# Graph layer: layer norm, edge messages, weighted neighbour sums, node update

A Trainium2 kernel in raw Bass, and a series of changes to it. Each change is traced through the code, then its result is given.

The kernel normalises node rows in chunks of 625 and turns them into per-node tables in DRAM, which Pool gathers by edge source in groups of 1024 edges. The Vector and Scalar engines share the layer norm and the elementwise work, the PE does the transposes and products, and sums per destination node are built with one-hot products in PSUM and added into `acc1` and `acc2`. A check on the indices sets `fast_i`, which picks between a fast path and a windowed one. Each engine has its own program, and only counted semaphores order them; Pool raises `consts_set` fifteen times for the constants it fills. Large buffers such as `stage`, `bld` and `nodes` are reused for different data in successive phases.

## The inputs

The reference program's inputs, by name, type and shape:

~~~text
x: float32 [6250, 64]
src: int32 [206250]
dst: int32 [206250]
edge_attr_64: float32 [206250, 64]
edge_weight: float32 [206250]
L0_gnn_W1: float32 [128, 64]
L0_gnn_b1: float32 [64]
L0_gnn_W2: float32 [64, 64]
L0_gnn_b2: float32 [64]
L0_gnn_U1: float32 [128, 64]
L0_gnn_c1: float32 [64]
L0_gnn_U2: float32 [64, 64]
L0_gnn_c2: float32 [64]
~~~

## The kernel

This version passes the check below. Parts that the changes do not touch are left out, as marked.

~~~python
from contextlib import ExitStack
import concourse.bass as bass
from concourse import mybir
ALU = mybir.AluOpType
ACT = mybir.ActivationFunctionType
F32 = mybir.dt.float32
I32 = mybir.dt.int32
BF16 = mybir.dt.bfloat16
F16 = mybir.dt.float16
AX_X = mybir.AxisListType.X
ds = bass.ds
P = 128
D = 64
T = 8
GE = P * T
W = 40
RING = 3
TWO = 2
NP = 125
BLK = 5
CN = NP * BLK
BC = BLK * D
WT = 6
PARTS = 3
FAR = -20000.0
ROUND = 12582912.0
SLACK = 31.0
STAGE = 4
SPLIT = 3
PIECES = 10
SLOTS = 4
ALONE = 6
def steps(eng, count, unroll, body):
    assert count % unroll == 0
    for slot in range(unroll):
        body(slot, slot)
    with eng.Fori(1, count // unroll) as turn:
        for slot in range(unroll):
            body(turn * unroll + slot, slot)
def piped(eng, count, unroll, stages, between=None, alone=None):
    assert count % unroll == 0
    longest = max(lag for lag, _ in stages)
    alone = alone or -(-max(longest, 1) // unroll) * unroll
    def step(c, s):
        for lag, body in stages:
            if not isinstance(c, int) or 0 <= c - lag < count:
                body(c - lag, (s - lag) % unroll)
# ... lines 48 to 56 left out
def unrolled(count, stages, at, between):
    for c in range(count + max(lag for lag, _ in stages)):
        if c == at:
            between()
        for lag, body in stages:
            if 0 <= c - lag < count:
                body(c - lag, (c - lag) % 2)
# ... lines 64 to 67 left out
    def step(c, s):
        for lag, body in stages:
            if not isinstance(c, int) or 0 <= c - lag < count:
                body(c - lag, (s - lag) % unroll)
# ... lines 72 to 78 left out
def wait_step(eng, sem, g, each=1):
    if not isinstance(g, int) or g >= 0:
        eng.wait_ge(sem, (g + 1) * each)
def wait_count(eng, sem, n):
    if n > 0:
        eng.wait_ge(sem, n)
def build(nc, x, src, dst, edge_attr, edge_weight, w1, b1, w2, b2, u1, c1, u2, c2, out):
    N = x.shape[0]
    E = src.shape[0]
    NB = N // NP
    CHUNKS = NB // BLK
    FULL = E // GE
    GROUPS = FULL + 1
    OVERLAP = FULL * GE - (E - GE)
    HALF = (GROUPS // 2 + 1, GROUPS // 2 - 1)
    BATCHES = GROUPS // 2
    TILES = GROUPS * T
    COLS = 2 * T * WT
    GC = T * WT
    ROW = NB * GC
    KEYS = NB * WT
    PARAMETERS = 9
    WINDOWS = -(-N // W)
# ... lines 102 to 104 left out
    SUMMED = [min(GROUPS, -int(-(CN * (c + 1) + SLACK) // per_group) + 1) for c in range(CHUNKS)]
    READY = [SUMMED[c] + 6 for c in range(CHUNKS)]
    def ready_for(b):
        return sum(READY[c] <= 2 * b + 2 for c in range(CHUNKS - 1))
    def direct_upto(b):
        return sum(ready_for(i) > 0 for i in range(b + 1))
    def pieces(b):
        low = ready_for(b)
        first = [(low, low + 1)] if low % 2 else []
        return first + [(c, c + 2) for c in range(low + low % 2, CHUNKS, 2)]
    FIRST_PIECE = [sum(len(pieces(i)) for i in range(b)) for b in range(BATCHES + 1)]
    LAST_BATCH = [(SUMMED[c] - 1) // 2 for c in range(CHUNKS)]
    table1 = nc.dram_tensor("table1", (N, D), F32, kind="Internal").ap()
    table2 = nc.dram_tensor("table2", (N, D), F32, kind="Internal").ap()
    adjacency = [nc.dram_tensor(f"adjacency{h}", (HALF[h], P, ROW), F32, kind="Internal").ap() for h in range(2)]
    partial = nc.dram_tensor("partial", (BATCHES, P, COLS), F32, kind="Internal").ap()
    with ExitStack() as ctx:
        def sb(name, shape, dt=F32):
            return ctx.enter_context(nc.sbuf_tensor(name, shape, dt))
        def psum(name, shape):
            return ctx.enter_context(nc.psum_tensor(name, shape, F32))
        def sem(name):
            return ctx.enter_context(nc.semaphore(name))
# ... lines 128 to 133 left out
        var = sb("var", [NP, NB])
        std = sb("std", [NP, NB])
        rstd = sb("rstd", [NP, NB])
        sq = sb("sq", [NP, 2, BC])
        nodes = sb("nodes", [P, 2 * N + W])
        hT = nodes[0:D + 1, 0:N]
        acc1 = nodes[0:D + 1, N:]
        acc2 = nodes[0:D, 0:N + W]
        t_stage = sb("t_stage", [D + 1, 2, CN])
        stage = sb("stage", [P, max(STAGE * ROW, 10 * GE)])
        tiles = stage[:, 0:STAGE * ROW].rearrange("p (s h c) -> p s h c", s=STAGE, h=NB)
        early = stage[:, 0:10 * GE].rearrange("g (k h e) -> g k h e", k=5, h=2)
        wgt_g = early[:, 0]
        dst_i = early[:, 1].bitcast(I32)
        rel_g = early[:, 1]
        src_i = early[:, 2].bitcast(I32)
        hi_g = early[:, 2]
        src_f = early[:, 3]
        key_g = early[:, 4]
        piece = stage[:, 0:PIECES * 4 * BLK * GC].rearrange("p (s w) -> p s w", s=PIECES)
# ... lines 154 to 179 left out
        hid = rings[:, 3 * TWO * T * D:].rearrange("p (s t f) -> p s t f", s=TWO, f=D + 1)
        rows = sb("rows", [P, RING, T, D])
        hot = sb("hot", [P, TWO, T, W])
        h_stage = hot[0:NP, :, :, :].rearrange("p s t w -> p (s t w)").rearrange("p (s f) -> p s f", s=2)
        key_now = sb("key_now", [P, T])
        QW = 2 * P
        KW = 2 * KEYS
        bld = sb("bld", [P, 2 * (QW + PARTS * QW + KW)])
        bld_bf = bld[:, :].bitcast(BF16)
        assert 2 * GROUPS * T <= 2 * (QW + PARTS * QW + KW) and PIECES * 4 * BLK * GC <= STAGE * ROW
        def quad(at, n):
            return bld_bf[:, 2 * at:2 * at + 4 * n].rearrange("p (e t) -> p e t", t=4)
        hot_eq = [quad(s * QW, P) for s in range(2)]
        hot_w = [[quad(2 * QW + s * (PARTS * QW + KW) + k * QW, P) for k in range(PARTS)] for s in range(2)]
        hot_key = [bld_bf[:, 2 * at:2 * at + 4 * KEYS].rearrange("p (t c) -> p t c", t=4)
                   for at in (2 * QW + PARTS * QW, 2 * QW + 2 * PARTS * QW + KW)]
        wgt = bld[:, 0:GROUPS * T].rearrange("p (g t) -> p g t", t=T)
        w_left = bld[:, GROUPS * T:2 * GROUPS * T].rearrange("p (g t) -> p g t", t=T)
        s_back = bld[:, 0:SLOTS * COLS].rearrange("p (s c) -> p s c", s=SLOTS)
# ... lines 199 to 225 left out
        add_bank = pair[2][0:D, 1, 0:2 * W]
        def wide(slot):
            return pair[slot][0:D, :, :].rearrange("f b n -> f (b n)")[:, 0:BLK * P].rearrange(
                "f (b n) -> f b n", n=P)
        def tall(slot):
            return pair[2][0:NP, slot, 0:BC]
# ... lines 232 to 333 left out
        def blocks(dram, c):
            return dram[ds(c * CN, CN), :].rearrange("(b p) f -> p b f", p=NP)
        def chunked(t, c):
            return t[:, ds(c * BC, BC)]
        def by_block(ap):
            return ap.rearrange("p (b f) -> p b f", f=D)
        def of_chunk(ap, c):
            return ap[:, ds(c * BLK, BLK)]
        def spread(ap, n):
            return ap.rearrange("p (b o) -> p b o", o=1).to_broadcast([ap.shape[0], ap.shape[1], n])
        def edge_row(place):
            return E - GE if isinstance(place, int) and place == 0 else (place - 1) * GE
        def first_of(h):
            return h * HALF[0]
        def gathered_wait(eng, g, slot, before):
            turns = -(-(before - slot) // RING) if before else 0
            if isinstance(g, int):
                eng.wait_ge(gathered[slot], (g // RING + 1 + turns) * 16 * T)
            else:
                eng.wait_ge(gathered[slot], ((g - slot) // RING + 1 + turns) * 16 * T)
        def kept_group(g):
            return (adjacency[0], g) if g < HALF[0] else (adjacency[1], g - HALF[0])
        def half_of(bank, i):
            return bank[i % 2 * D:(i % 2 + 1) * D, :]
        def load_x(eng, c):
            eng.dma_start(by_block(chunked(x_all, c)), blocks(x, c)).then_inc(x_loaded[c], 16)
        def load_groups(eng, tile, dram, loaded):
            split = (HALF[0] - 1) * GE
            for h, g0, n, start in ((0, 1, HALF[0] - 1, 0), (1, 0, HALF[1], split)):
                many = n // 16 * 16
                of = dram[start:start + n * GE].rearrange("(g e) -> g e", e=GE)
                eng.dma_start(tile[g0:g0 + many, h, :], of[0:many, :]).then_inc(loaded, 16)
                eng.dma_start(tile[g0 + many:g0 + n, h, :], of[many:n, :]).then_inc(loaded, 16)
            eng.dma_start(tile[0:1, 0, :], dram[E - GE:E].rearrange("(o e) -> o e", o=1)).then_inc(loaded, 16)
        block = ctx.enter_context(nc.Block())
        @block.sync
        def _(sp):
            for c in range(CHUNKS):
                load_x(sp, c)
            def load_ea(g, slot):
                wait_step(sp, ea_turned, g - TWO)
                rows_of = edge_attr[ds(edge_row(g), GE), :].rearrange("(t p) f -> p t f", p=P)
                sp.dma_start(ea_ring[:, slot, :].rearrange("p (t f) -> p t f", f=D),
                             rows_of).then_inc(ea_loaded[slot], 16)
            def store_t1(c, slot):
                wait_step(sp, t1_staged, c)
                sp.dma_start(blocks(table1, c), by_block(chunked(row_all, c))).then_inc(t1_stored[slot], 16)
            for c in range(CHUNKS):
                store_t1(c, c % 2)
            for s in range(2):
                sp.wait_ge(t1_stored[s], 16 * CHUNKS // 2)
            def store_adjacency(g):
                skip = ready_for(g // 2) * BLK * GC
                sp.wait_ge(tile_kept, (g + 1) * T)
                dram, at = kept_group(g)
                sp.dma_start(dram[at, :, skip:ROW], stage[:, g % STAGE * ROW + skip:(g % STAGE + 1) * ROW]
                             ).then_inc(adj_stored[g % STAGE], 16)
            def store_partial(b):
                n = direct_upto(b)
                sp.wait_ge(direct_kept, n)
                sp.dma_start(partial[b, :, :], s_stage[:, n % 2, :]).then_inc(s_stored[n % 2], 16)
            def load_partial(b):
                n = direct_upto(b) - 1
                if n >= SLOTS:
                    sp.wait_ge(piece_used, FIRST_PIECE[b - SLOTS + 1])
                sp.dma_start(s_back[:, n % SLOTS, :], partial[b, :, :]).then_inc(s_loaded[n % SLOTS], 16)
            def load_piece(b, n, low, high):
                slot = n % PIECES
                if n >= PIECES:
                    sp.wait_ge(piece_used, n - PIECES + 1)
                width = (high - low) * BLK * GC
                dram, at = kept_group(2 * b)
                sp.dma_start(piece[:, slot, 0:2 * width].rearrange("p (g w) -> p g w", g=2),
                             dram[at:at + 2, :, low * BLK * GC:high * BLK * GC].rearrange("g p w -> p g w")).then_inc(piece_loaded[slot], 16)
            def store_out(c, slot):
                wait_step(sp, out_staged, c)
                sp.dma_start(blocks(out, c), by_block(chunked(x_all, c))).then_inc(out_stored[slot], 16)
# ... lines 411 to 422 left out
            def fast_end():
                sp.wait_ge(direct_kept, direct_upto(BATCHES - 1))
                for s in range(STAGE):
                    sp.wait_ge(adj_stored[s], 16 * len(range(s, GROUPS, STAGE)))
                for s in range(2):
                    n = direct_upto(BATCHES - 1)
# ... lines 429 to 440 left out
            def store_t2(c, slot):
                wait_step(sp, h2_staged, c)
                sp.dma_start(blocks(table2, c), by_block(chunked(row_all, c))).then_inc(t2_stored[slot], 16)
# ... lines 444 to 458 left out
        def _(pool):
            pool.memset(eps[:, :], 1e-5).then_inc(consts_set, 1)
            pool.memset(ones[:, :], 1.0).then_inc(consts_set, 1)
            pool.memset(ident[:, :], 0.0).then_inc(pool_step, 1)
            pool.memset(w1b2[:, :], 0.0).then_inc(pool_step, 1)
            pool.wait_ge(pool_step, 2)
            pool.affine_select(out=ident[:, :], in_=ident[:, :], compare_op=ALU.not_equal, fill=1.0, base=0,
                               pattern=[[-1, P]], channel_multiplier=1).then_inc(consts_set, 1)
            pool.iota(iota[:, :], [[1, 2 * W]], base=0, channel_multiplier=0,
                      allow_small_or_imprecise_dtypes=True).then_inc(consts_set, 1)
            pool.memset(bad[:, :], 0.0).then_inc(consts_set, 1)
            pool.memset(t_stage[:, :, :], 1.0).then_inc(consts_set, 1)
            pool.dma_start(w1a[0:D, :], w1[0:D, :]).then_inc(w1_loaded, 16)
            pool.dma_start(w1a[D:D + 1, :], b1.rearrange("(o f) -> o f", o=1)).then_inc(w1_loaded, 16)
            for to, of in ((w1b2[0:D, 0:D], w1[D:2 * D, :]),
# ... lines 474 to 477 left out
                           (u2_s[D:D + 1, :], c2.rearrange("(o f) -> o f", o=1))):
                pool.dma_start(to, of).then_inc(par_loaded, 16)
            for t in (t_base, t_max, t_min):
                pool.memset(t[:, :, :], 0.0).then_inc(consts_set, 1)
            pool.memset(base[:, :], 0.0).then_inc(consts_set, 1)
            pool.iota(least[:, :], [[HALF[0], 2]], base=-1, channel_multiplier=1,
                      allow_small_or_imprecise_dtypes=True).then_inc(consts_set, 1)
            pool.memset(t_cols[:, :, :], FAR).then_inc(consts_set, 1)
            pool.iota(col_off[:, :, :], [[W, 2], [0, T], [1, WT]], base=0, channel_multiplier=0,
                      allow_small_or_imprecise_dtypes=True).then_inc(consts_set, 1)
            pool.wait_ge(consts_set, 13)
            pool.memset(hT[D:D + 1, :], 1.0).then_inc(ones_set, 1)
            pool.wait_ge(ones_set, 1)
            pool.memset(acc1[:, :], 0.0).then_inc(consts_set, 1)
            pool.memset(hid[:, :, :, D:D + 1], 1.0).then_inc(consts_set, 1)
            pool.iota(iota_key[:, :], [[1, KEYS]], base=0, channel_multiplier=0,
                      allow_small_or_imprecise_dtypes=True).then_inc(iotas_set, 1)
            pool.iota(iota_lo[:, :, :], [[1, P], [0, 4]], base=0, channel_multiplier=0,
                      allow_small_or_imprecise_dtypes=True).then_inc(iotas_set, 1)
            pool.wait_ge(src_loaded, 80)
            for h in range(2):
                n = HALF[h]
                pool.tensor_copy(src_f[0:n, h, :], src_i[0:n, h, :]).then_inc(src_made, 1)
            for h in range(2):
                n = HALF[h]
                pool.wait_ge(src_made, h + 1)
                pool.tensor_scalar(hi_g[0:n, h, :], src_f[0:n, h, :], (NP - 1) / 2.0, 1.0 / NP, ALU.subtract,
                                   ALU.mult).then_inc(hi_made, 1)
            for h in range(2):
                n = HALF[h]
                pool.wait_ge(hi_made, h + 1)
                pool.tensor_scalar(hi_g[0:n, h, :], hi_g[0:n, h, :], ROUND, None, ALU.add).then_inc(hi_made, 1)
            for h in range(2):
                n = HALF[h]
                pool.wait_ge(hi_made, h + 3)
                pool.tensor_scalar(hi_g[0:n, h, :], hi_g[0:n, h, :], -ROUND, None, ALU.add).then_inc(hi_made, 1)
            def gather(table, g, slot):
                for t in range(T):
                    pool.indirect_dma_start(
                        out=rows[:, slot, t, :], out_offset=None, in_=table,
                        in_offset=bass.IndirectOffsetOnAxis(ap=idx[:, g, t:t + 1], axis=0),
                    ).then_inc(gathered[slot], 16)
            def gather1(g):
                if g >= RING:
                    pool.wait_ge(pre_made, g - RING + 1)
                gather(table1, g, g % RING)
            def gather2(g):
                if g >= RING:
                    pool.wait_ge(group_done, GROUPS + g - RING + 1)
                gather(table2, g, g % RING)
            pool.wait_ge(consts_set, 15)
            pool.wait_ge(iotas_set, 2)
            pool.wait_ge(ones_set, 1)
            pool.wait_ge(kept_act, 4)
            for s in range(2):
                pool.wait_ge(t1_stored[s], 16 * CHUNKS // 2)
            for g in range(GROUPS):
                gather1(g)
            pool.wait_ge(pre_made, GROUPS)
            pool.wait_ge(fast_made, 2)
            fast = pool.value_load(fast_i[0:1, 0:1], min_val=0, max_val=1)
            with pool.If(fast > 0):
# ... lines 540 to 546 left out
        def _(act):
            def square(n):
                def body(c, slot):
                    wait_step(act, ln_cent, c + (n - 1) * CHUNKS)
                    act.activation(sq[:, slot, :], chunked(cent, c), ACT.Square).then_inc(ln_sq, 1)
                return body
            def root(n):
                def body(c, slot):
                    wait_step(act, ln_var, c + (n - 1) * CHUNKS)
                    act.activation(of_chunk(std, c), of_chunk(var, c), ACT.Sqrt, bias=eps[0:NP, :],
                                   scale=1.0 / D).then_inc(ln_std, 1)
                return body
            load_groups(act, src_i, src, src_loaded)
            load_groups(act, dst_i, dst, dst_loaded)
            load_groups(act, wgt_g, edge_weight, wgt_loaded)
            act.wait_ge(consts_set, 1)
            act.activation(fast_f[0:NP, :], eps[0:NP, :], ACT.Sqrt)
            def stage_hT(c, slot):
                wait_step(act, h_turned, c)
                act.copy(hT[0:D, ds(c * CN, CN)].rearrange("f (b n) -> f b n", n=NP),
                         wide(slot)[:, :, 0:NP]).then_inc(hT_staged, 1)
            def stage_t1(c, slot):
                wait_step(act, t1_made, c)
                act.copy(chunked(row_all, c), tall(slot)).then_inc(t1_staged, 1)
            def keep(j, to):
                h, q = j // 2 % 2, j % 2
                g0, n = first_of(h), HALF[h]
                act.wait_ge(table_turned, j + 1)
                act.copy(to[:, g0:g0 + n, 4 * q:4 * q + 4],
                         pair[3][:, j % 2, :].rearrange("p (t g) -> p g t", g=P)[:, 0:n, :]).then_inc(kept_act, 1)
            def keep_sources():
                for j in range(4):
                    keep(j, idx)
            unrolled(CHUNKS, ((1, root(1)), (0, square(1)), (2, stage_hT), (3, stage_t1)), 6, keep_sources)
            for j in range(4, 8):
                keep(j, lo)
            for j in range(8, 12):
                keep(j, wgt)
            act.wait_ge(base_turned, 2)
# ... lines 586 to 596 left out
            def keep_eaT(g, slot, bank):
                wait_step(act, ea_turned, g)
                wait_step(act, q_made, g - TWO)
                act.copy(eaT[:, slot, :, :].rearrange("p a e -> p (a e)"), bank).then_inc(eaT_kept, 1)
            def make_hid(g, slot):
                wait_step(act, pre_made, g)
                wait_step(act, group_done, g - TWO)
                act.activation(hid[:, slot, :, 0:D], pre[:, slot, :, :], ACT.Relu).then_inc(hid_made, 1)
            def keep_tile(g, t):
                i = g * T + t
                if t == 0 and g >= STAGE:
                    act.wait_ge(adj_stored[g % STAGE], 16 * (g // STAGE))
                    wait_count(act, direct_done, direct_upto((g - STAGE) // 2))
                act.wait_ge(tile_built, i + 1)
                act.copy(tiles[:, g % STAGE, :, t * WT:(t + 1) * WT],
                         build_bank[i % 3][:, 0:KEYS].rearrange("p (h w) -> p h w", w=WT)).then_inc(tile_kept, 1)
            def keep_partial(b):
                n = direct_upto(b)
                act.wait_ge(direct_done, n)
                if n > 2:
                    act.wait_ge(s_stored[n % 2], 16 * ((n - 1) // 2))
                act.copy(s_stage[:, n % 2, :], u_bank[0]).then_inc(direct_kept, 1)
            def relu_g(c, half):
                cols = (0, SPLIT * NP) if half == 0 else (SPLIT * NP, CN)
                act.wait_ge(g_made, 2 * c + half + 1)
                wait_count(act, up_made, c)
                act.activation(t_stage[0:D, 0, cols[0]:cols[1]], mid_bank[0:D, 0:cols[1] - cols[0]],
                               ACT.Relu).then_inc(g_staged, 1)
            def clear_sums(c):
                last = N + W if c == CHUNKS - 1 else (c + 1) * CN
                act.wait_ge(g_made, 2 * c + 2)
                act.activation(acc2[:, c * CN:last], ones[0:D, 0:1].to_broadcast([D, last - c * CN]), ACT.Copy,
                               scale=0.0).then_inc(acc2_cleared, 1)
# ... lines 630 to 657 left out
            def keep_u(b):
                act.wait_ge(piece_used, FIRST_PIECE[b + 1])
                if b == 0:
                    act.wait_ge(pads_cleared, 1)
                wait_count(act, u_turned, b - 1)
                act.copy(u_side[:, b % 2, :].rearrange("p (g c) -> p g c", g=2)[:, :, 0:GC],
                         u_bank[b % 2].rearrange("p (g c) -> p g c", g=2)).then_inc(u_kept, 1)
            def keep_turned(b):
                act.wait_ge(u_turned, b + 1)
                wait_count(act, f_made, b - 1)
                act.copy(u_turn[:, b % 2, :], turn_bank).then_inc(u_turn_kept, 1)
            def fast_end():
                for i in range(BATCHES + 1):
                    if i < BATCHES:
                        keep_u(i)
                    if i >= 1:
                        keep_turned(i - 1)
            def stage_g(c, slot):
                wait_step(act, g_made, c)
                wait_step(act, up_made, c - 2)
                act.activation(t_stage[0:D, slot, :].rearrange("f (b n) -> f b n", n=NP),
                               wide(slot)[:, :, 0:NP], ACT.Relu).then_inc(g_staged, 1)
            def stage_a(c, slot):
                wait_step(act, a_turned, c - 2)
                act.copy(t_stage[0:D, slot, :], acc2[:, ds(c * CN, CN)]).then_inc(a_staged, 1)
            def slow_eaT(g, slot):
                keep_eaT(g, slot, pair[slot][:, 0, :])
# ... lines 685 to 689 left out
            with act.Else():
                act.wait_ge(table_turned, 20)
                act.wait_ge(kept_dve, 8)
                in_turns(act, GROUPS, TWO, ((2, make_hid), (0, slow_eaT)), ALONE)
                piped(act, CHUNKS, 2, ((0, stage_g), (2, root(2)), (1, square(2))))
# ... lines 695 to 700 left out
        def _(pe):
            def hold():
                pe.sem_inc(pe_held, 1)
# ... lines 704 to 712 left out
            def turn_sources():
                for j in range(4):
                    pe.wait_ge(src_made, j // 2 + 1)
                    if j >= 2:
                        pe.wait_ge(kept_act, j - 1)
                    turn_half(j)
# ... lines 719 to 777 left out
            def turn_ea(g, slot, bank):
                pe.wait_ge(ea_loaded[slot], g // TWO * 16 + 16) if isinstance(g, int) else \
                    pe.wait_ge(ea_loaded[slot], (g - slot) // TWO * 16 + 16)
                for a in range(T // 2):
                    last = pe.transpose(bank[:, a * P:(a + 1) * P],
                                        ea_ring[:, slot, a * P:(a + 1) * P], ident[:, :])
                last.then_inc(ea_turned, 1)
            def make_q(g, slot, bank):
                wait_step(pe, eaT_kept, g)
                for a in range(T // 2):
                    last = pe.matmul(bank[:, a * P:(a + 1) * P], eaT[:, slot, a, :], w1b2[:, :],
                                     start=True, stop=True)
                last.then_inc(q_made, 1)
            def segment(out, lhs, slot, hot_slot, m):
                for t in range(T):
                    last = pe.matmul(out[0:m, 0:W], lhs[:, slot, t, 0:m], hot[:, hot_slot, t, :],
                                     start=(t == 0), stop=(t == T - 1))
                return last
            def sum_hid(g, slot):
                wait_step(pe, hot_made, g)
                wait_step(pe, hid_made, g)
                wait_step(pe, acc_added, g - 1)
                segment(sum_bank, hid, slot, slot, D + 1).then_inc(group_done, 1)
# ... lines 801 to 834 left out
            def make_up(c):
                pe.wait_ge(g_staged, 2 * c + 2)
                for b in range(BLK):
                    last = pe.matmul(mid_bank[0:NP, b * D:(b + 1) * D], t_stage[:, 0, b * NP:(b + 1) * NP],
                                     u2_s[:, :], start=True, stop=True)
                last.then_inc(up_made, 1)
# ... lines 841 to 870 left out
            def multiply(b):
# ... lines 872 to 878 left out
                for i, (low, high) in enumerate(pieces(b)):
                    n = FIRST_PIECE[b] + i
                    slot = n % PIECES
                    pe.wait_ge(piece_loaded[slot], 16 * (n // PIECES + 1))
                    if b == 0 and high == CHUNKS:
                        pe.wait_ge(h2_staged, CHUNKS)
# ... lines 885 to 890 left out
            def turn_u(b):
                pe.wait_ge(u_kept, b + 1)
                wait_count(pe, u_turn_kept, b)
                pe.matmul(turn_bank, u_side[:, b % 2, :], twice[:, :], start=True, stop=True).then_inc(u_turned, 1)
            def put(b):
                pe.wait_ge(u_turn_kept, b + 1)
                pe.wait_ge(place_made, b + 1)
                wait_count(pe, acc2_added, 2 * b)
                pe.matmul(add_bank, u_turn[:, b % 2, :], place_hot[:, b % 2, :], start=True,
                          stop=True).then_inc(f_made, 1)
            def turn_sums(c):
                pe.wait_ge(acc2_added, 2 * (LAST_BATCH[c] + 1))
# ... lines 903 to 920 left out
            def slow_turn(g, slot):
                wait_step(pe, eaT_kept, g - TWO)
                turn_ea(g, slot, pair[slot][:, 0, :])
            def slow_q(g, slot):
                wait_step(pe, pre_made, g - TWO)
                make_q(g, slot, pair[slot][:, 1, :])
# ... lines 927 to 933 left out
            def slow1(g, slot):
                wait_step(pe, hid_made, g)
                windows(lambda: segment(pair[3][:, 0, :], hid, slot, 0, D + 1), whot_made, g, g)
            def slow2(g, slot):
                gathered_wait(pe, g, slot, GROUPS)
                windows(lambda: segment(pair[3][:, 0, :], rows, slot, 0, D), whot_weighed, g, g + GROUPS)
# ... lines 940 to 973 left out
        def _(dve):
            def centre(n):
                def body(c, slot):
                    k = c + (n - 1) * CHUNKS
                    dve.tensor_reduce(of_chunk(row_sum, c), by_block(chunked(x_all, c)), AX_X,
                                      ALU.add).then_inc(ln_sum, 1)
                    wait_step(dve, ln_sum, k)
                    dve.tensor_scalar(of_chunk(mean, c), of_chunk(row_sum, c), 1.0 / D, None,
                                      ALU.mult).then_inc(ln_mean, 1)
                    wait_step(dve, ln_mean, k)
                    dve.tensor_tensor(by_block(chunked(cent, c)), by_block(chunked(x_all, c)),
                                      spread(of_chunk(mean, c), D), ALU.subtract).then_inc(ln_cent, 1)
                return body
            def variance(n):
                def body(c, slot):
                    wait_step(dve, ln_sq, c + (n - 1) * CHUNKS)
                    dve.tensor_reduce(of_chunk(var, c), by_block(sq[:, slot, :]), AX_X, ALU.add).then_inc(ln_var, 1)
                return body
            def normalise(n, c, to, staged):
                k = c + (n - 1) * CHUNKS
                wait_step(dve, ln_std, k)
                dve.reciprocal(of_chunk(rstd, c), of_chunk(std, c)).then_inc(ln_rstd, 1)
                wait_step(dve, ln_rstd, k)
                dve.scalar_tensor_tensor(out=by_block(to), in0=by_block(chunked(cent, c)), scalar=0.0,
                                         in1=spread(of_chunk(rstd, c), D), op0=ALU.max,
                                         op1=ALU.mult).then_inc(staged, 1)
            def stage_h(c, slot):
                wait_step(dve, h_turned, c - 2)
                normalise(1, c, h_stage[:, slot, :], h_staged)
            def centre_x(c, slot):
                dve.wait_ge(x_loaded[c], 16)
                centre(1)(c, slot)
            unrolled(CHUNKS, ((1, variance(1)), (0, centre_x), (1, stage_h)), 0, lambda: None)
            def tiled(ap):
                return ap.rearrange("g (t e) -> g t e", t=T)
            dve.wait_ge(consts_set, 13)
            dve.wait_ge(dst_loaded, 80)
            for h in range(2):
                n = HALF[h]
                dve.tensor_copy(t_base[0:n, h, :], tiled(dst_i[0:n, h, :])[:, :, 0]).then_inc(t_base_made, 1)
                dve.tensor_copy(base[0:n, h:h + 1], dst_i[0:n, h, 0:1]).then_inc(base_begun, 1)
            for h in range(2):
                n = HALF[h]
                dve.wait_ge(t_base_made, h + 1)
                dve.tensor_tensor(tiled(key_g[0:n, h, :]), tiled(dst_i[0:n, h, :]), spread(t_base[0:n, h, :], P),
                                  ALU.subtract).then_inc(t_rel_made, 1)
            for h in range(2):
                n = HALF[h]
                dve.wait_ge(t_rel_made, h + 1)
                dve.tensor_reduce(t_max[0:n, h, :], tiled(key_g[0:n, h, :]), AX_X, ALU.max).then_inc(t_range_made, 1)
                dve.tensor_reduce(t_min[0:n, h, :], tiled(key_g[0:n, h, :]), AX_X, ALU.min).then_inc(t_range_made, 1)
            dve.wait_ge(base_begun, 2)
# ... lines 1026 to 1030 left out
            dve.wait_ge(t_range_made, 4)
            dve.tensor_scalar(t_bad[:, :, :], t_min[:, :, :], 0.0, None, ALU.is_lt).then_inc(t_bad_made, 1)
            dve.wait_ge(t_off_made, 2)
            dve.tensor_tensor(t_end[:, :, :], t_off[:, :, :], t_max[:, :, :], ALU.add).then_inc(t_off_made, 1)
            dve.wait_ge(t_bad_made, 1)
            dve.scalar_tensor_tensor(out=t_bad[:, :, :], in0=t_max[:, :, :], scalar=WT - 0.5, in1=t_bad[:, :, :],
                                     op0=ALU.is_gt, op1=ALU.add).then_inc(t_bad_made, 1)
            for h in range(2):
                for o in range(2):
# ... lines 1040 to 1045 left out
            dve.scalar_tensor_tensor(out=t_bad[:, :, :], in0=t_off[:, :, :], scalar=0.0, in1=t_bad[:, :, :],
                                     op0=ALU.is_lt, op1=ALU.add).then_inc(t_bad_made, 1)
            dve.wait_ge(least_made, 1)
            for h in range(2):
                n = HALF[h]
                dve.tensor_tensor(bad[0:n, 2 * T + h:2 * T + h + 1], base[0:n, h:h + 1], least[0:n, h:h + 1],
                                  ALU.is_lt).then_inc(bad_made, 1)
            dve.wait_ge(t_bad_made, 3)
            dve.wait_ge(t_off_made, 3)
            dve.scalar_tensor_tensor(out=bad[:, 0:2 * T].rearrange("g (h t) -> g h t", t=T), in0=t_end[:, :, :],
                                     scalar=W - 0.5, in1=t_bad[:, :, :], op0=ALU.is_gt,
                                     op1=ALU.add).then_inc(bad_made, 1)
            for h in range(2):
                n = HALF[h]
                dve.wait_ge(hi_made, 5 + h)
                dve.scalar_tensor_tensor(out=lo_g[0:n, h, :], in0=hi_g[0:n, h, :], scalar=-float(NP),
                                         in1=src_f[0:n, h, :], op0=ALU.mult, op1=ALU.add).then_inc(lo_made, 1)
            for h in range(2):
                n = HALF[h]
                dve.wait_ge(hi_made, 5 + h)
                dve.scalar_tensor_tensor(out=key_g[0:n, h, :], in0=hi_g[0:n, h, :], scalar=float(WT),
                                         in1=key_g[0:n, h, :], op0=ALU.mult, op1=ALU.add
                                         ).then_inc(key_masked if h else key_made, 1)
                if h == 0:
                    dve.wait_ge(key_made, 1)
                    dve.memset(key_g[0:1, 0, 0:OVERLAP], FAR).then_inc(key_masked, 1)
            dve.wait_ge(w2_turned, 1)
            dve.tensor_copy(w2bT[:, :], pair[3][0:D, 0, 0:D + 1]).then_inc(w2_kept, 1)
            dve.wait_ge(w2u_made, 1)
            dve.tensor_copy(w2u[:, :], pair[3][0:D + 1, 1, 0:D]).then_inc(w2u_kept, 1)
            dve.wait_ge(bad_summed, 1)
            dve.tensor_reduce(bad_all[:, :], pair[3][:, 0, 0:2 * T + 2], AX_X, ALU.add).then_inc(bad_counted, 1)
            dve.wait_ge(bad_counted, 1)
            dve.tensor_scalar(fast_f[:, :], bad_all[:, :], 0.5, None, ALU.is_lt).then_inc(fast_made, 1)
            dve.wait_ge(fast_made, 1)
            dve.tensor_copy(fast_i[:, :], fast_f[:, :]).then_inc(fast_made, 1)
            dve.tensor_scalar(base[:, :], base[:, :], fast_f[:, :], None, ALU.mult).then_inc(base_set, 1)
            dve.tensor_tensor(twice[:, :], ident[:, 0:D], ident[:, D:P], ALU.add).then_inc(twice_made, 1)
            dve.wait_ge(base_set, 1)
            for h in range(2):
                n = HALF[h]
                dve.tensor_scalar(rel_g[0:n, h, :], dst_i[0:n, h, :], base[0:n, h:h + 1], None,
                                  ALU.subtract).then_inc(rel_masked if h else rel_made, 1)
                if h == 0:
                    dve.wait_ge(rel_made, 1)
                    dve.memset(rel_g[0:1, 0, 0:OVERLAP], FAR).then_inc(rel_masked, 1)
            def keep(j, to):
                h, q = j // 2 % 2, j % 2
                g0, n = first_of(h), HALF[h]
                dve.wait_ge(table_turned, j + 1)
                dve.tensor_copy(to[:, g0:g0 + n, 4 * q:4 * q + 4],
                                pair[3][:, j % 2, :].rearrange("p (t g) -> p g t", g=P)[:, 0:n, :]).then_inc(kept_dve, 1)
            for j in range(12, 16):
                keep(j, key)
            for j in range(16, 20):
                keep(j, rel)
            dve.wait_ge(kept_act, 12)
            dve.tensor_copy(part[0][:, :, :], wgt).then_inc(w_split, 1)
            dve.wait_ge(w_split, 1)
            dve.tensor_tensor(w_left, wgt, part[0][:, :, :], ALU.subtract).then_inc(w_split, 1)
            dve.wait_ge(w_split, 2)
# ... lines 1107 to 1111 left out
            dve.wait_ge(base_made, 1)
            dve.wait_ge(kept_dve, 8)
            dve.wait_ge(w_split, 5)
            dve.wait_ge(iotas_set, 2)
            dve.wait_ge(consts_set, 15)
            fast = dve.value_load(fast_i[0:1, 0:1], min_val=0, max_val=1)
            iota_bc = iota[:, 0:W].rearrange("p (o w) -> p o w", o=1).to_broadcast([P, T, W])
            def over_window(ap):
                return ap.rearrange("p (t o) -> p t o", o=1).to_broadcast([P, T, W])
            def over(ap, n):
                return ap.rearrange("p (o t) -> p o t", o=1).to_broadcast([P, n, 4])
            def at_group(table, g):
                return table[:, g, :] if isinstance(g, int) else table[:, ds(g, 1), :].rearrange("p o t -> p (o t)")
            def add_product(g, place, bank):
# ... lines 1126 to 1129 left out
                dve.tensor_tensor(pre[:, slot, :, :], rows[:, place % RING, :, :],
                                  bank.rearrange("p (t f) -> p t f", f=D), ALU.add).then_inc(pre_made, 1)
            def make_hot(g):
                wait_step(dve, group_done, g - TWO)
                dve.tensor_tensor(hot[:, g % TWO, :, :], iota_bc, over_window(rel[:, g, :]),
                                  ALU.is_equal).then_inc(hot_made, 1)
            def add_sums(g):
                start = dve.value_load(base_row[0:1, g:g + 1], min_val=0, max_val=N)
                to = acc1[:, ds(start, W)]
                wait_step(dve, group_done, g)
                wait_step(dve, acc_added, g - 1)
                dve.tensor_tensor(to, to, sum_bank[0:D + 1, 0:W], ALU.add).then_inc(acc_added, 1)
            def make_quad(q):
                g, t = q // 2, q % 2 * 4
                wait_count(dve, tile_built, 4 * (q - 1))
                dve.tensor_tensor(hot_eq[q % 2], iota_lo[:, :, :], over(lo[:, g, t:t + 4], P), ALU.is_equal).then_inc(eq_made, 1)
                for u in range(4):
                    dve.tensor_scalar(hot_key[q % 2][:, u, :], iota_key[:, :], key[:, g, t + u:t + u + 1], None,
# ... lines 1148 to 1152 left out
            def add_up(c, up):
                wait_step(dve, up_made, c)
                dve.tensor_tensor(chunked(x_all, c), chunked(x_all, c), up, ALU.add).then_inc(x1_made, 1)
                wait_step(dve, x1_made, c)
            def stage_h2(c, slot):
                normalise(2, c, chunked(row_all, c), h2_staged)
# ... lines 1159 to 1178 left out
            def put(b):
                for o in range(2):
# ... lines 1181 to 1184 left out
                    wait_count(dve, acc2_added, 2 * b + o)
                    dve.tensor_tensor(to, to, add_bank[:, o * W:(o + 1) * W], ALU.add).then_inc(acc2_added, 1)
            def fast_end():
                dve.wait_ge(tile_built, TILES)
                dve.memset(bld[:, 512:512 + 2 * P], 0.0).then_inc(pads_cleared, 1)
                dve.wait_ge(acc2_cleared, CHUNKS)
                for i in range(BATCHES + 4):
# ... lines 1192 to 1197 left out
                    for c in range(CHUNKS):
                        if i == LAST_BATCH[c] + 3:
                            dve.wait_ge(a_turned, c + 1)
                            dve.tensor_tensor(chunked(x_all, c), chunked(x_all, c), mid_bank[0:NP, 0:BC],
                                              ALU.add).then_inc(out_staged, 1)
            def windows(acc, m, g, done, weigh):
                n0 = (g + done) * WINDOWS
                dve.tensor_copy(key_now[:, :], at_group(rel, g)).then_inc(key_moved, 1)
                moved0 = (g + done) * (WINDOWS + 1)
                with dve.Fori(0, WINDOWS) as k:
# ... lines 1208 to 1211 left out
                    if weigh:
                        dve.tensor_tensor(hot[:, 0, :, :], hot[:, 0, :, :], over_window(at_group(wgt, g)),
                                          ALU.mult).then_inc(whot_weighed, 1)
                    dve.tensor_scalar(key_now[:, :], key_now[:, :], -float(W), None,
                                      ALU.add).then_inc(key_moved, 1)
                    dve.wait_ge(wseg_made, n0 + k + 1)
                    to = acc[:, ds(k * W, W)]
                    dve.tensor_tensor(to, to, pair[3][0:m, 0, 0:W], ALU.add).then_inc(wacc_added, 1)
                    dve.wait_ge(wacc_added, n0 + k + 1)
            def slow1(g, place):
                add_product(g, place, pair[place % TWO][:, 1, :])
                windows(acc1, D + 1, g, 0, False)
                dve.wait_ge(group_done, g + 1)
            def slow2(g, slot):
                windows(acc2, D, g, GROUPS, True)
                dve.wait_ge(group_done, g + 1 + GROUPS)
            def slow_up(c, slot):
                add_up(c, tall(slot))
            def slow_out(c, slot):
                wait_step(dve, a_turned, c)
                dve.tensor_tensor(chunked(x_all, c), chunked(x_all, c), tall(slot),
                                  ALU.add).then_inc(out_staged, 1)
# ... lines 1234 to 1245 left out
_INS = ['x', 'src', 'dst', 'edge_attr_64', 'edge_weight', 'L0_gnn_W1', 'L0_gnn_b1', 'L0_gnn_W2', 'L0_gnn_b2',
        'L0_gnn_U1', 'L0_gnn_c1', 'L0_gnn_U2', 'L0_gnn_c2']
def kernel(**inputs):
# ... lines 1249 to 1254 left out
    for name in _INS:
        a = _np.ascontiguousarray(inputs[name])
        arrays[f"in_{name}_dram"] = a
        args.append(nc.dram_tensor(f"in_{name}_dram", a.shape, _mybir.dt.from_np(a.dtype), kind="ExternalInput").ap())
    shape = _np.asarray(inputs['x']).shape
    args.append(nc.dram_tensor("out_0_dram", shape, _mybir.dt.float32, kind="ExternalOutput").ap())
# ... lines 1261 to 1264 left out
~~~

## The check

Each version is built for the chip and then run in the instruction-level simulator with its race detector on. The run must end, and the outputs must be finite and agree with the reference within bounds. A version can fail by a data race (a PSUM bank conflict among them), a semaphore race, a deadlock, NaN or inf, wrong values, a read of memory that it has not written, or a refusal by the build. The simulator fills memory that was never written with NaN and refuses most reads of bytes that still belong to an earlier tile.

## Change 1, to the kernel above

This one passes the check and is taken as given; some later changes start from it.

~~~diff
--- before.py
+++ after.py
@@ -20,7 +20,7 @@
 BLK = 5
 CN = NP * BLK
 BC = BLK * D
-WT = 6
+WT = 7
 PARTS = 3
 FAR = -20000.0
 ROUND = 12582912.0
@@ -140,8 +140,8 @@
         acc1 = nodes[0:D + 1, N:]
         acc2 = nodes[0:D, 0:N + W]
         t_stage = sb("t_stage", [D + 1, 2, CN])
-        stage = sb("stage", [P, max(STAGE * ROW, 10 * GE)])
-        tiles = stage[:, 0:STAGE * ROW].rearrange("p (s h c) -> p s h c", s=STAGE, h=NB)
+        stage = sb("stage", [P, STAGE * ROW])
+        tiles = stage[:, :].rearrange("p (s h c) -> p s h c", s=STAGE, h=NB)
         early = stage[:, 0:10 * GE].rearrange("g (k h e) -> g k h e", k=5, h=2)
         wgt_g = early[:, 0]
         dst_i = early[:, 1].bitcast(I32)
@@ -186,7 +186,7 @@
         KW = 2 * KEYS
         bld = sb("bld", [P, 2 * (QW + PARTS * QW + KW)])
         bld_bf = bld[:, :].bitcast(BF16)
-        assert 2 * GROUPS * T <= 2 * (QW + PARTS * QW + KW) and PIECES * 4 * BLK * GC <= STAGE * ROW
+        assert 2 * GROUPS * T <= 2 * (QW + PARTS * QW + KW)
         def quad(at, n):
             return bld_bf[:, 2 * at:2 * at + 4 * n].rearrange("p (e t) -> p e t", t=4)
         hot_eq = [quad(s * QW, P) for s in range(2)]
@@ -368,8 +368,9 @@
         block = ctx.enter_context(nc.Block())
         @block.sync
         def _(sp):
-            for c in range(CHUNKS):
+            for c in range(0, CHUNKS, 2):
                 load_x(sp, c)
+            load_groups(sp, dst_i, dst, dst_loaded)
             def load_ea(g, slot):
                 wait_step(sp, ea_turned, g - TWO)
                 rows_of = edge_attr[ds(edge_row(g), GE), :].rearrange("(t p) f -> p t f", p=P)
@@ -557,12 +558,15 @@
                                    scale=1.0 / D).then_inc(ln_std, 1)
                 return body
             load_groups(act, src_i, src, src_loaded)
-            load_groups(act, dst_i, dst, dst_loaded)
+            for c in range(1, CHUNKS, 2):
+                load_x(act, c)
             load_groups(act, wgt_g, edge_weight, wgt_loaded)
             act.wait_ge(consts_set, 1)
             act.activation(fast_f[0:NP, :], eps[0:NP, :], ACT.Sqrt)
             def stage_hT(c, slot):
                 wait_step(act, h_turned, c)
+                wait_step(act, t1_made, c - 2)
+                act.copy(t_stage[0:D, slot, :].rearrange("f (b n) -> f b n", n=NP), wide(slot)[:, :, 0:NP])
                 act.copy(hT[0:D, ds(c * CN, CN)].rearrange("f (b n) -> f b n", n=NP),
                          wide(slot)[:, :, 0:NP]).then_inc(hT_staged, 1)
             def stage_t1(c, slot):
@@ -572,8 +576,8 @@
                 h, q = j // 2 % 2, j % 2
                 g0, n = first_of(h), HALF[h]
                 act.wait_ge(table_turned, j + 1)
-                act.copy(to[:, g0:g0 + n, 4 * q:4 * q + 4],
-                         pair[3][:, j % 2, :].rearrange("p (t g) -> p g t", g=P)[:, 0:n, :]).then_inc(kept_act, 1)
+                act.copy(to[:, g0:g0 + n, 4 * q:4 * q + 4].rearrange("p g t -> p t g"),
+                         pair[3][:, j % 2, :].rearrange("p (t g) -> p t g", g=P)[:, :, 0:n]).then_inc(kept_act, 1)
             def keep_sources():
                 for j in range(4):
                     keep(j, idx)
~~~

## Change 2, on top of change 1

~~~diff
--- before.py
+++ after.py
@@ -565,8 +565,6 @@
             act.activation(fast_f[0:NP, :], eps[0:NP, :], ACT.Sqrt)
             def stage_hT(c, slot):
                 wait_step(act, h_turned, c)
-                wait_step(act, t1_made, c - 2)
-                act.copy(t_stage[0:D, slot, :].rearrange("f (b n) -> f b n", n=NP), wide(slot)[:, :, 0:NP])
                 act.copy(hT[0:D, ds(c * CN, CN)].rearrange("f (b n) -> f b n", n=NP),
                          wide(slot)[:, :, 0:NP]).then_inc(hT_staged, 1)
             def stage_t1(c, slot):
@@ -1097,8 +1095,8 @@
                 h, q = j // 2 % 2, j % 2
                 g0, n = first_of(h), HALF[h]
                 dve.wait_ge(table_turned, j + 1)
-                dve.tensor_copy(to[:, g0:g0 + n, 4 * q:4 * q + 4],
-                                pair[3][:, j % 2, :].rearrange("p (t g) -> p g t", g=P)[:, 0:n, :]).then_inc(kept_dve, 1)
+                dve.tensor_copy(to[:, g0:g0 + n, 4 * q:4 * q + 4].rearrange("p g t -> p t g"),
+                                pair[3][:, j % 2, :].rearrange("p (t g) -> p t g", g=P)[:, :, 0:n]).then_inc(kept_dve, 1)
             for j in range(12, 16):
                 keep(j, key)
             for j in range(16, 20):
~~~

This change removes the copy into `t_stage` and its wait on `t1_made` from `stage_hT`, and makes the Vector engine's `keep` walk its columns in another order. Two things are to be checked: whether no reader of `t_stage` depends on the removed copy, and whether both sides of the rewritten `tensor_copy` in `keep` pair the same elements as before.

The copy that goes wrote rows `0:D` of one slot of `t_stage` and carried no increment, so no count changes; no line that came in with it reads `t_stage`. `relu_g` writes columns 0 to 375 and 375 to 625 of slot 0, and `make_up` waits for `g_staged` at `2 * c + 2`, both halves. `stage_g` and `stage_a` each fill all 625 columns of a slot. Row `D` holds Pool's 1.0 and lay outside the copy. The dropped wait asked for `t1_made` at c - 1, which `stage_t1(c - 2)` had already waited for one turn earlier on the same queue, so no order is lost.

In `keep`, `"p (t g) -> p t g"` with `g=P` makes source element (t, g) column 128t + g of the bank. The output, turned by `"p g t -> p t g"`, makes (t, g) the element `to[p, g0 + g, 4q + t]`. The old form paired the same two with g outermost. Both sides are 4 by n, each element is named once, and the wait on `table_turned` and the increment on `kept_dve` stay.

Verdict: it passes the check.

Result: the version passed the check.

## Change 3, on top of change 2

~~~diff
--- before.py
+++ after.py
@@ -486,9 +486,7 @@
             pool.memset(t_cols[:, :, :], FAR).then_inc(consts_set, 1)
             pool.iota(col_off[:, :, :], [[W, 2], [0, T], [1, WT]], base=0, channel_multiplier=0,
                       allow_small_or_imprecise_dtypes=True).then_inc(consts_set, 1)
-            pool.wait_ge(consts_set, 13)
             pool.memset(hT[D:D + 1, :], 1.0).then_inc(ones_set, 1)
-            pool.wait_ge(ones_set, 1)
             pool.memset(acc1[:, :], 0.0).then_inc(consts_set, 1)
             pool.memset(hid[:, :, :, D:D + 1], 1.0).then_inc(consts_set, 1)
             pool.iota(iota_key[:, :], [[1, KEYS]], base=0, channel_multiplier=0,
@@ -1008,7 +1006,7 @@
             unrolled(CHUNKS, ((1, variance(1)), (0, centre_x), (1, stage_h)), 0, lambda: None)
             def tiled(ap):
                 return ap.rearrange("g (t e) -> g t e", t=T)
-            dve.wait_ge(consts_set, 13)
+            dve.wait_ge(consts_set, 12)
             dve.wait_ge(dst_loaded, 80)
             for h in range(2):
                 n = HALF[h]
@@ -1071,6 +1069,11 @@
                 if h == 0:
                     dve.wait_ge(key_made, 1)
                     dve.memset(key_g[0:1, 0, 0:OVERLAP], FAR).then_inc(key_masked, 1)
+            for h in range(2):
+                n = HALF[h]
+                dve.wait_ge(src_made, h + 1)
+                dve.scalar_tensor_tensor(out=lo_g[0:n, h, :], in0=hi_g[0:n, h, :], scalar=-float(NP),
+                                         in1=src_f[0:n, h, :], op0=ALU.mult, op1=ALU.add).then_inc(lo_made, 1)
             dve.wait_ge(w2_turned, 1)
             dve.tensor_copy(w2bT[:, :], pair[3][0:D, 0, 0:D + 1]).then_inc(w2_kept, 1)
             dve.wait_ge(w2u_made, 1)
~~~

This change removes two Pool waits around the `hT` memset, lowers a Vector-engine wait on `consts_set` to 12, and adds a second loop that writes `lo_g` and increments `lo_made`. Two things are to be checked: whether the second write of `lo_g` is ordered against readers released by `lo_made`, and whether `consts_set` at 12 covers every constant the Vector engine then uses.

The two loops compute `lo_g` from the same `hi_g` and `src_f`, and `lo_made` now rises to 4. Between them the Vector engine waits on `hi_made`, `key_made` and `src_made`, none of which a reader raises, so a reader released at 1 or 2 can still be reading during the second write. That is a fault, though the values are equal. A count of 12 ends with `t_cols`; the `col_off` iota stands ahead of the `src_f` copies in each core's queue, and `stage_h` has waited on those through `ln_std`, `keep_sources` and `src_made`.

An earlier fault lies on Pool. With `pool.wait_ge(consts_set, 13)` gone, the memset of `hT[D:D + 1, :]` issues straight behind the `col_off` iota. The Trainium skill's GPSIMD reference says that consecutive Pool instructions are no barrier between cores. The iota's partitions 64 to 79 are core 4's; the memset's one row at partition 64 is its first share, core 0's. Core 0 can write there while core 4 still does: a race. Pool's passes over `hi_g`, which the Vector loops await, are queued behind this memset, so it is met first.

Verdict: it fails with a data race.

Result: the version failed with a data race.

~~~text
RaceCondition: Serialization hazard (Pool instruction with Q7 core 4 writing SBUF partitions 64-79 then Pool instruction with Q7 core 0 writing SBUF partitions 64-79): the earlier instruction is Pool instruction #31 and engine Pool is only synchronized with Pool instructions through #8 when the current instruction issues; two Q7 cores both reading, or both writing, the same 16 SBUF partitions at the same time can corrupt data and hang the Pool engine (seen on trn2 hardware). Make the Pool engine wait for the earlier instruction's completion before it issues the current one.
Earlier instruction:
I-2054 :  PL Iota out=[dt.float32@col_off_set:[[112, 128], [1, 112]]] pattern=[[40, 2], [0, 8], [1, 7]] base=0 channel_multiplier=0  update:S[consts_set]++1
Current instruction:
[cut]
~~~

## Change 4, on top of change 1

~~~diff
--- before.py
+++ after.py
@@ -565,8 +565,6 @@
             act.activation(fast_f[0:NP, :], eps[0:NP, :], ACT.Sqrt)
             def stage_hT(c, slot):
                 wait_step(act, h_turned, c)
-                wait_step(act, t1_made, c - 2)
-                act.copy(t_stage[0:D, slot, :].rearrange("f (b n) -> f b n", n=NP), wide(slot)[:, :, 0:NP])
                 act.copy(hT[0:D, ds(c * CN, CN)].rearrange("f (b n) -> f b n", n=NP),
                          wide(slot)[:, :, 0:NP]).then_inc(hT_staged, 1)
             def stage_t1(c, slot):
@@ -576,8 +574,8 @@
                 h, q = j // 2 % 2, j % 2
                 g0, n = first_of(h), HALF[h]
                 act.wait_ge(table_turned, j + 1)
-                act.copy(to[:, g0:g0 + n, 4 * q:4 * q + 4].rearrange("p g t -> p t g"),
-                         pair[3][:, j % 2, :].rearrange("p (t g) -> p t g", g=P)[:, :, 0:n]).then_inc(kept_act, 1)
+                act.copy(to[:, g0:g0 + n, 4 * q:4 * q + 4],
+                         pair[3][:, j % 2, :].rearrange("p (t g) -> p g t", g=P)[:, 0:n, :]).then_inc(kept_act, 1)
             def keep_sources():
                 for j in range(4):
                     keep(j, idx)
~~~

This change removes the copy into `t_stage` and its wait on `t1_made` from `stage_hT`, and returns the Scalar engine's `keep` to its earlier column order. Two things are to be checked: whether no later reader needs what that copy put in `t_stage`, and whether the restored `act.copy` in `keep` pairs the same elements of `to` and `pair[3]`.

`t_stage` has its own writers ahead of each printed use. `relu_g` covers columns 0 to 375 and then 375 to 625 of slot 0, and `make_up` reads after `g_staged` reaches `2 * c + 2`. `stage_g` and `stage_a` rewrite rows `0:D` of a whole slot. Pool's memset supplies row `D`, which the removed copy never reached. That copy raised no semaphore, so nothing was released by it, and `hT` still gets its own copy with `hT_staged`. The removed wait wanted `t1_made` at c - 1; `stage_t1(c - 2)`, one turn earlier on the Scalar queue, waits for that same value.

The restored `act.copy` takes the bank as `"p (t g) -> p g t"` with `g=P`, cut to `[:, 0:n, :]`, so element (g, t) is column 128t + g. It goes to `to[p, g0 + g, 4q + t]`. The form it replaces walked t outside and g inside on both sides and paired the same column with the same element. Shapes are n by 4 on both sides, and `table_turned` and `kept_act` are used with the same counts.

Verdict: it passes the check.

Result: the version passed the check.

## Change 5, on top of change 2

~~~diff
--- before.py
+++ after.py
@@ -1008,7 +1008,7 @@
             unrolled(CHUNKS, ((1, variance(1)), (0, centre_x), (1, stage_h)), 0, lambda: None)
             def tiled(ap):
                 return ap.rearrange("g (t e) -> g t e", t=T)
-            dve.wait_ge(consts_set, 13)
+            dve.wait_ge(consts_set, 12)
             dve.wait_ge(dst_loaded, 80)
             for h in range(2):
                 n = HALF[h]
@@ -1060,17 +1060,17 @@
             for h in range(2):
                 n = HALF[h]
                 dve.wait_ge(hi_made, 5 + h)
-                dve.scalar_tensor_tensor(out=lo_g[0:n, h, :], in0=hi_g[0:n, h, :], scalar=-float(NP),
-                                         in1=src_f[0:n, h, :], op0=ALU.mult, op1=ALU.add).then_inc(lo_made, 1)
-            for h in range(2):
-                n = HALF[h]
-                dve.wait_ge(hi_made, 5 + h)
                 dve.scalar_tensor_tensor(out=key_g[0:n, h, :], in0=hi_g[0:n, h, :], scalar=float(WT),
                                          in1=key_g[0:n, h, :], op0=ALU.mult, op1=ALU.add
                                          ).then_inc(key_masked if h else key_made, 1)
                 if h == 0:
                     dve.wait_ge(key_made, 1)
                     dve.memset(key_g[0:1, 0, 0:OVERLAP], FAR).then_inc(key_masked, 1)
+            for h in range(2):
+                n = HALF[h]
+                dve.wait_ge(src_made, h + 1)
+                dve.scalar_tensor_tensor(out=lo_g[0:n, h, :], in0=hi_g[0:n, h, :], scalar=-float(NP),
+                                         in1=src_f[0:n, h, :], op0=ALU.mult, op1=ALU.add).then_inc(lo_made, 1)
             dve.wait_ge(w2_turned, 1)
             dve.tensor_copy(w2bT[:, :], pair[3][0:D, 0, 0:D + 1]).then_inc(w2_kept, 1)
             dve.wait_ge(w2u_made, 1)
~~~

This change lowers the Vector engine's wait on `consts_set` to 12, and moves the `lo_g` loop behind the `key_g` loop with a wait on `src_made` in place of `hi_made`. Two things are to be checked: whether `col_off` is complete before the Vector engine first relies on it, and whether `hi_g` is final for both halves when `lo_g` is computed.

The `col_off` iota makes the thirteenth increment on `consts_set`, so 12 alone does not cover it. The Vector engine comes to this wait behind its first `unrolled` loop. `piece` takes `PIECES * 4 * BLK * GC` columns of the `STAGE * ROW` in `stage`, which needs `NB` of at least 50, so `CHUNKS` is at least 10, and `stage_h(5)` waits for `ln_std` at 6. Scalar raises that at turn 6, after `keep_sources`, which waits for the tables that the PE turns behind `pe.wait_ge(src_made, j // 2 + 1)`. Pool raises `src_made` behind `pool.wait_ge(consts_set, 13)`, so `col_off` is already complete.

Pool's three passes over `hi_g` bring `hi_made` to 2, 4 and 6. The `key_g` loop, now ahead on the same queue, waits for 5 and 6, so both halves are final when `lo_g` is computed; the first pass had waited for `src_f` through `src_made`. The `key_g` loop writes `early[:, 4]`, while `lo_g` is made from `early[:, 2]` and `early[:, 3]`. `lo_made` still rises once per half, and the `key_g` loop waits for nothing made from `lo_g`.

Verdict: it passes the check.

Result: the version passed the check.
